# A change to a kernel

A Trainium2 kernel in raw Bass. Each change is traced through the code before it is run; then its result is given, and at the end why.

## The inputs

From the reference program:

~~~python
kernel_name = 'mk_decoder_postln_d2_seqx_r8_7b1a79'
~~~

The reference program's inputs, by name, type and shape:

~~~text
x: float32 [32, 128, 128]
ctx_1024: float32 [32, 77, 128]
fside_Bx16xSxS2_0: float32 [32, 16, 128, 77]
fside_SxS2_0: float32 [128, 77]
mask_BxS2_bf0: bool [32, 77]
L0_attn_wq: float32 [128, 128]
L0_attn_wk: float32 [128, 128]
L0_attn_wv: float32 [128, 128]
L0_attn_wo: float32 [128, 128]
L0_xattn_Wq1: float32 [8, 128, 16]
L0_xattn_Wk1: float32 [8, 128, 16]
L0_xattn_Wv1: float32 [8, 128, 16]
L0_xattn_Wo1: float32 [128, 128]
L0_xattn_Wq2: float32 [8, 128, 16]
L0_xattn_Wk2: float32 [8, 128, 16]
L0_xattn_Wv2: float32 [8, 128, 16]
L0_xattn_Wo2: float32 [128, 128]
L0_xattn_E1: float32 [64, 128]
L0_xattn_D1: float32 [128, 64]
L0_xattn_E2: float32 [64, 128]
L0_xattn_D2: float32 [128, 64]
L0_xattn_g1: float32 [128]
L0_xattn_b1: float32 [128]
L0_xattn_g2: float32 [128]
L0_xattn_b2: float32 [128]
L0_xattn_g3: float32 [128]
L0_xattn_b3: float32 [128]
L0_ffn_router_w: float32 [8, 128]
L0_ffn_router_bias: float32 [8]
L0_ffn_sw1: float32 [128, 256]
L0_ffn_sw3: float32 [128, 256]
L0_ffn_sw2: float32 [256, 128]
L0_ffn_ew1: float32 [8, 128, 128]
L0_ffn_ew2: float32 [8, 128, 128]
L1_attn_ln_w: float32 [128]
L1_attn_ln_b: float32 [128]
L1_attn_W_in: float32 [128, 512]
L1_attn_conv_w: float32 [256, 1, 4]
L1_attn_conv_b: float32 [256]
L1_attn_W_xproj: float32 [256, 40]
L1_attn_W_dt: float32 [8, 256]
L1_attn_b_dt: float32 [256]
L1_attn_A_log: float32 [256, 16]
L1_attn_D_param: float32 [256]
L1_attn_W_out: float32 [256, 128]
L1_xattn_Wq: float32 [128, 128]
L1_xattn_bq: float32 [128]
L1_xattn_Wk: float32 [128, 128]
L1_xattn_bk: float32 [128]
L1_xattn_Wv: float32 [128, 128]
L1_xattn_bv: float32 [128]
L1_xattn_Wo: float32 [128, 128]
L1_xattn_bo: float32 [128]
L1_ffn_gate_W: float32 [8, 128]
L1_ffn_W_gate: float32 [8, 512, 128]
L1_ffn_W_up: float32 [8, 512, 128]
L1_ffn_W_down: float32 [8, 128, 512]
~~~

## The kernel

This version passes the check below. Parts that the changes do not touch are left out, as marked.

~~~python
from contextlib import ExitStack
import concourse.bass as bass
import numpy as np
from concourse import mybir
F32 = mybir.dt.float32
BF16 = mybir.dt.bfloat16
ALU = mybir.AluOpType
ACT = mybir.ActivationFunctionType
AX_X = mybir.AxisListType.X
P = 128
B = 32
D = 128
GB = 4
NG = B // GB
T = GB * P
S2 = 77
EPS = 1e-5
BIG = 1e30
UPTO = 6
class Core:
    def __init__(self, nc, ctx, dram):
        self.nc, self.ctx, self.dram, self.phase = nc, ctx, dram, []
    def sb(self, name, shape, dt=F32, ctx=None):
        return (ctx or self.ctx).enter_context(self.nc.sbuf_tensor(name, shape, dt))
    def sem(self, name):
        return self.ctx.enter_context(self.nc.semaphore(name))
    def sems(self, prefix, names):
        made = {n: self.nc.alloc_semaphore(name=prefix + n) for n in names.split()}
        self.phase += made.values()
        return made
# ... lines 31 to 37 left out
def flat(ap):
    return ap.rearrange("p b d -> p (b d)")
def ln_stats(dve, nc, src, ln, s, n):
    for b in range(GB):
        ins = nc.vector.bn_stats(ln["st"][:, b, :], src[:, b, :])
    dve.drain()
    for b in range(GB):
        ins = nc.vector.bn_aggr(ln["mv"][:, b, :], ln["st"][:, b, :])
# ... lines 46 to 54 left out
        ins = nc.vector.tensor_scalar(out[:, b, :], src[:, b, :], ln["mv"][:, b, 0:1], ln["rs"][:, b:b + 1],
                                      ALU.subtract, ALU.mult)
# ... lines 57 to 60 left out
        ins = nc.vector.scalar_tensor_tensor(out[:, b, :], src[:, b, :], ln["mv"][:, b, 0:1], ln["rs"][:, b:b + 1].to_broadcast([P, D]),
                                             ALU.subtract, ALU.mult)
    ins.then_inc(done, 1)
LN_SEMS = "st mv lv rs"
# ... lines 65 to 68 left out
def pipeline(eng, slot, shift, n, setup, early, prepare, step, end, second=-1):
# ... lines 70 to 94 left out
    with eng.Fori(0, NG // 2 - 1) as k:
        body(k * 2, 0, 2)
        body(k * 2 + 1, 1, 2)
    body(NG - 2, 0, 1)
    body(NG - 1, 1, 0)
def attention(c, tag, cross, W, wsem, wcount, xsem=None, first=None):
    nc, X, PS = c.nc, c.X, c.PS
    H, DH, HG = 16, 8, 4
    KL = S2 if cross else P
    HU = 8
# ... lines 105 to 118 stand in the diff
    E = sb("E", [P, 2, HU, KL])
    PT = sb("PT", [KL, 2, HU, P])
    mx = sb("mx", [P, 2, HU])
    sm = sb("sm", [P, GB * H])
    rr = sb("rr", [P, GB * H])
    rx = sb("rx", [P, GB, D])
    rT = sb("rT", [D, T])
    one = sb("one", [P, 1])
# ... lines 127 to 139 stand in the diff
    def bank(i, rows=P, n=512):
        return PS[0:rows, i, 0:n]
    def scores(gp):
        return PS[:, gp, 0:HG * KL].rearrange("p (j k) -> p j k", j=HG)
    def units(hf):
        return PS[:, 2 * hf:2 * hf + 2, 0:HG * KL].rearrange("p i (j k) -> p i j k", j=HG)
    def schedule(eng, prelude, body):
        prelude()
        with eng.Fori(0, NG // 2 - 1) as i:
            body(i * 2, 0, 2)
            body(i * 2 + 1, 1, 2)
        body(NG - 2, 0, 1)
        body(NG - 1, 1, 0)
    with nc.Block() as block:
        @block.sync
        def _(sp):
            if first is not None:
# ... lines 157 to 179 stand in the diff
            def prelude():
                nc.gpsimd.memset(one[:, :], 1.0).then_inc(s["z"], 1)
                pool.wait_ge(s["z"], 1)
                if xsem is not None:
                    pool.wait_ge(xsem[0], 16)
# ... lines 185 to 194 stand in the diff
                pool.wait_ge(s["xTp"], 1)
                rows(1)
            def body(g, par, left):
                if left:
                    if left == 2:
                        pool.wait_ge(s["xTp"], g + 2)
                        rows(g + 2)
                    keys(g + 1, 1 - par)
                if cross:
                    nc.gpsimd.tensor_tensor(XB[:, :, :], group(c, g), W["bo"][:, :].rearrange("p (o d) -> p o d", o=1).to_broadcast([P, GB, D]), ALU.add).then_inc(s["y2"], 1)
                pool.wait_ge(s["rr"], g + 1)
                nc.gpsimd.tensor_tensor(rx[:, :, :].rearrange("p b (h d) -> p (b h) d", d=DH), rr[:, :].rearrange("p (m o) -> p m o", o=1).to_broadcast([P, GB * H, DH]),
                                        one[:, :].rearrange("p (m o) -> p m o", o=1).to_broadcast([P, GB * H, DH]), ALU.mult).then_inc(s["ex"], 1)
# ... lines 208 to 210 left out
        def _(act):
            def exps(g, u):
                act.wait_ge(s["d"], g * UN + u + 1)
                nc.scalar.activation(E[:, u % 2], DD[:, u % 2], ACT.Exp, scale=SCALE).then_inc(s["e"], 1)
            def x_transposed(g):
                act.wait_ge(s["xTp"], g + 1)
                nc.scalar.copy(xT[:, :], bank(AUX)).then_inc(s["xT"], 1)
            def values(g, par, at=AUX):
                act.wait_ge(s["vp"], g + 1)
                nc.scalar.copy(V[:, par].rearrange("p m (j c) -> p m j c", c=32 + DH)[:, :, :, 0:DH], bank(at).rearrange("p (m j d) -> p m j d", j=HG, d=DH)).then_inc(s["v"], 1)
            def context(g, at=AUX):
                act.wait_ge(s["cTp"], g + 1)
                nc.scalar.copy(flat(cT[:, :, :]), bank(at, D, GB * S2)).then_inc(s["cT"], 1)
            def keys(g):
                act.wait_ge(s["kp"], g * 2 + 1)
                act.wait_ge(s["bd"], g * HG)
                nc.scalar.activation(flat(kT[:, :, :]), bank(AUX, D, GB * S2), ACT.Identity, bias=W["bk"][:, 0:1]).then_inc(s["k"], 1)
# ... lines 228 to 234 stand in the diff
                nc.scalar.activation(flat(kT[:, :, :]), bank(FIRST_K, D, GB * S2), ACT.Identity, bias=W["bk"][:, 0:1]).then_inc(s["k"], 1)
            def slot(g, u, left):
                act.wait_ge(s["ptp"], g * UN + u + 1)
                act.wait_ge(s["o_ready"], g * UN + (u if u else 0))
                nc.scalar.copy(PT[:, u % 2], PS[0:KL, 4:6, :].rearrange("p i (h q) -> p (i h) q", q=P)).then_inc(s["pt"], 1)
                if u + 1 < UN or left:
                    act.wait_ge(s["sm"], g * UN + u)
                    exps(g + (u + 1) // UN, (u + 1) % UN)
            def prelude():
                if first is not None:
# ... lines 245 to 255 stand in the diff
                    act.wait_ge(s["zv"], 1)
                    values(0, 0, FIRST_V)
                exps(0, 0)
                act.wait_ge(s["ptp"], 1)
                nc.scalar.copy(PT[:, 0], PS[0:KL, 4:6, :].rearrange("p i (h q) -> p (i h) q", q=P)).then_inc(s["pt"], 1)
                exps(0, 1)
                x_transposed(1)
            def body(g, par, left):
                for u in range(1, UN):
                    slot(g, u, left)
                    if left:
                        if cross:
# ... lines 268 to 275 left out
                act.wait_ge(s["rTp"], g + 1)
                nc.scalar.copy(rT[:, :], bank(AUX)).then_inc(s["rc"], 1)
# ... lines 278 to 282 left out
        @block.vector
        def _(dve):
            def less_max(g, par, u):
                hf, b = u % 2, u // 2
                at = g * UN + u + 1
                d = DD[:, u % 2].rearrange("p (i j) k -> p i j k", i=2)
                m = mx[:, u % 2, :].rearrange("p (i j) -> p i j", i=2)
                mb = mx[:, u % 2, :].rearrange("p (i j o) -> p i j o", i=2, o=1).to_broadcast([P, 2, HG, KL])
# ... lines 291 to 309 stand in the diff
            def rotate(g, i, at=AUX):
                f4 = W["cos" if i % 2 == 0 else "sin"][:, :].rearrange("p (o k) -> p o k", o=1).to_broadcast([D, GB, P])
                t4 = lambda ap: ap.rearrange("p (b k) -> p b k", b=GB)
                dve.wait_ge(s["kp"], g * 4 + i + 1)
                nc.vector.tensor_tensor(t4(R[:, i, :]), t4(bank(at)), f4, ALU.mult).then_inc(s["rot"], 1)
            def values(g, par, at=AUX):
                dve.wait_ge(s["vp"], g + 1)
                for b in range(GB):
                    ins = nc.vector.tensor_tensor(V[:, par, 4 * b:4 * b + 4].rearrange("p m (j c) -> p m j c", c=32 + DH)[:, :, :, 0:DH],
                                                  PS[0:KL, at, b * D:(b + 1) * D].rearrange("p (m j d) -> p m j d", j=HG, d=DH),
                                                  W["bv"][0:KL, :].rearrange("p (m j d) -> p m j d", j=HG, d=DH), ALU.add)
                ins.then_inc(s["v"], 1)
            def prelude():
                if first is not None:
                    first["dve"](dve)
                nc.vector.memset(V[:, :, :, :], 0.0).then_inc(s["zv"], 1)
# ... lines 326 to 331 stand in the diff
                        rotate(0, i, i)
                    dve.wait_ge(s["rot"], 4)
                    nc.vector.tensor_tensor(QM[:, 0, :], R[:, 2, :], R[:, 3, :], ALU.add).then_inc(s["q"], 1)
                if xsem is not None:
                    dve.wait_ge(xsem[0], 16)
                    dve.wait_ge(xsem[1], 16)
                less_max(0, 0, 0)
                less_max(0, 0, 1)
# ... lines 340 to 344 left out
            def body(g, par, left):
                for u in range(2, UN):
# ... lines 347 to 349 left out
                    else:
                        sums(g, u)
                        dve.wait_ge(s["sm"], g * UN + UN)
                        nc.vector.reciprocal(rr[:, :], sm[:, :]).then_inc(s["rr"], 1)
# ... lines 354 to 362 left out
                dve.wait_ge(s["rc"], g + 1)
                dve.wait_ge(s["o_ready"], g * UN + UN + 1)
                nc.vector.tensor_tensor(oT[:, :], bank(OUT), rT[:, :], ALU.mult).then_inc(s["oT"], 1)
                if left:
                    dve.wait_ge(s["rr"], g + 1)
                    sums(g + 1, 0)
                dve.wait_ge(s["yp"], g + 1)
                if cross:
                    dve.wait_ge(s["y2"], g + 1)
                nc.vector.tensor_tensor(flat(Y[:, :, :]), bank(AUX), flat(XB[:, :, :] if cross else group(c, g)), ALU.add).then_inc(s["yr"], 1)
                dve.wait_ge(s["yr"], g + 1)
# ... lines 374 to 382 left out
        def _(pe):
            def transpose_x(g):
                pe.wait_ge(s["xs"], g + 1)
                for b in range(GB):
                    ins = nc.tensor.transpose(PS[:, AUX, b * P:(b + 1) * P], Xs[:, b, :], c.identf[:, :])
                ins.then_inc(s["xTp"], 1)
            def transpose_context(g, at=AUX):
                pe.wait_ge(s["cs"], g * 16 + 16)
                if at == AUX:
                    pe.wait_ge(s["xT"], g + 1)
                for b in range(GB):
                    ins = nc.tensor.transpose(PS[0:D, at, b * S2:(b + 1) * S2], Cs[:, b, :], c.identf[0:S2, 0:S2])
                ins.then_inc(s["cTp"], 1)
            def project(g, i):
                if cross:
                    if i == 0:
                        pe.wait_ge(s["cT"], g + 1)
                        nc.tensor.matmul(bank(AUX, D, GB * S2), W["wk"][:, :], flat(cT[:, :, :]), start=True, stop=True).then_inc(s["kp"], 1)
                    else:
                        pe.wait_ge(s["k"], g + 1)
                        nc.tensor.matmul(bank(AUX), W["wq"][:, :], xT[:, :], start=True, stop=True).then_inc(s["kp"], 1)
                else:
                    if i == 0:
                        pe.wait_ge(s["xT"], g + 1)
                    else:
                        pe.wait_ge(s["rot"], g * 4 + i)
                    nc.tensor.matmul(bank(AUX), W[("wk", "wkp", "wq", "wqp")[i]][:, :], xT[:, :], start=True, stop=True).then_inc(s["kp"], 1)
            def project_values(g, at=AUX):
                if at == AUX:
                    if cross:
                        pe.wait_ge(s["q"], g + 1)
                    else:
                        pe.wait_ge(s["rot"], g * 4 + 4)
                for b in range(GB):
                    src = cT[:, b, :] if cross else xT[:, b * P:(b + 1) * P]
                    ins = nc.tensor.matmul(PS[0:KL, at, b * D:(b + 1) * D], src, W["wv"][:, :], start=True, stop=True)
                ins.then_inc(s["vp"], 1)
            def score(g, par, u):
# ... lines 421 to 433 stand in the diff
                                               start=False, stop=True)
                ins.then_inc(s["s_ready"], 1)
            def transpose_p(g, u):
                pe.wait_ge(s["e"], g * UN + u + 1)
                for h in range(HU):
                    ins = nc.tensor.transpose(PS[0:KL, 4 + h // 4, (h % 4) * P:(h % 4 + 1) * P], E[:, u % 2, h, :], c.identf[:, :])
                ins.then_inc(s["ptp"], 1)
            def outputs(g, par, u):
                hf, b = u % 2, u // 2
                pe.wait_ge(s["pt"], g * UN + u + 1)
                if u == 0:
                    pe.wait_ge(s["v"], g + 1)
                for h in [i % 2 * HG + i // 2 for i in range(HU)]:
                    gp, j = 2 * hf + h // HG, h % HG
                    ins = nc.tensor.matmul(PS[32 * gp:32 * gp + 32, OUT, b * P:(b + 1) * P], V[:, par, b * 4 + gp, 32 * j:32 * j + 32], PT[:, u % 2, h, :],
                                           start=(j == 0), stop=(j == HG - 1))
                ins.then_inc(s["o_ready"], 1)
            def first_projections():
                pe.wait_ge(wsem, wcount)
                if cross:
                    transpose_context(0, FIRST_V)
                    pe.wait_ge(s["cT"], 1)
                    nc.tensor.matmul(bank(FIRST_K, D, GB * S2), W["wk"][:, :], flat(cT[:, :, :]), start=True, stop=True).then_inc(s["kp"], 1)
                    pe.wait_ge(s["xT"], 1)
                    nc.tensor.matmul(bank(FIRST_Q), W["wq"][:, :], xT[:, :], start=True, stop=True).then_inc(s["kp"], 1)
                    project_values(0, FIRST_V + 1)
                else:
                    pe.wait_ge(s["xT"], 1)
                    for i, w in enumerate(("wk", "wkp", "wq", "wqp")):
                        nc.tensor.matmul(bank(i), W[w][:, :], xT[:, :], start=True, stop=True).then_inc(s["kp"], 1)
# ... lines 464 to 475 left out
            def body(g, par, left):
                for u in range(1, UN):
                    pe.wait_ge(s["pt"], g * UN + u)
# ... lines 479 to 495 left out
                    if u == UN - 1:
                        pe.wait_ge(s["ex"], g + 1)
# ... lines 498 to 501 left out
                        ins.then_inc(s["rTp"], 1)
                    outputs(g, par, u)
                if left:
                    pe.wait_ge(s["pt"], g * UN + UN)
                    transpose_p(g + 1, 0)
                    score(g + 1, 1 - par, 2)
                pe.wait_ge(s["oT"], g + 1)
                for b in range(GB):
                    ins = nc.tensor.matmul(PS[:, AUX, b * D:(b + 1) * D], oT[:, b * P:(b + 1) * P], W["wo"][:, :], start=True, stop=True)
                ins.then_inc(s["yp"], 1)
                if left:
                    outputs(g + 1, 1 - par, 0)
                if left == 2:
                    pe.wait_ge(s["yr"], g + 1)
# ... lines 516 to 520 left out
def linear_attention_block(c, W, wsem, wcount, out):
    nc, X, PS = c.nc, c.X, c.PS
    H, DH, HID = 8, 16, 128
    W8 = 8
    W16 = P // W8
    KL = {1: P, 2: S2}
    LANES = 4
    NI = NG // LANES
    ctx = ExitStack()
    row = lambda ap: ap.rearrange("p (o d) -> p o d", o=1).to_broadcast([P, GB, D])
    bd = lambda ap: ap.rearrange("p (b d) -> p b d", b=GB)
    heads = lambda ap: ap.rearrange("p b (h d) -> p (b h) d", h=H)
    each = lambda ap, n: ap.rearrange("p (m o) -> p m o", o=1).to_broadcast([n, GB * H, DH])
    class Lane:
        def __init__(self, i):
            sb = lambda n, sh, dt=F32: c.sb(f"x{i}_" + n, sh, dt, ctx)
            self.i = i
            self.s = c.sems(f"x{i}_", "cs cTp cT yTp yT q k v vs d e rc pk pq a bda sTp sT bm tt o n "
# ... lines 539 to 542 left out
            self.Cs = sb("Cs", [S2, GB, D])
            self.cT = sb("cT", [D, GB, S2])
            self.DD = sb("DD", [P, 2, GB, D])
            self.E = sb("E", [P, 2, GB, D])
            self.mx = sb("mx", [P, 2, GB * H])
            self.sm = sb("sm", [P, 2, GB * H])
# ... lines 549 to 555 left out
        def bank(self, k, r=P):
            return PS[0:r, 2 * self.i + k, :]
# ... lines 558 to 560 left out
    wp, ws, sm1 = c.sems("x_", "wp ws m1").values()
    own = c.sems("x_", "mx sm z lv ng rs")
# ... lines 563 to 586 left out
    with nc.Block() as block:
        @block.sync
        def _(sp):
            for g in range(NI):
                for L in lanes:
                    if g:
                        sp.wait_ge(L.s["cTp"], g)
                    n = (g * LANES + L.i) * GB
                    sp.dma_start(L.Cs[:, :, :], c.dram["ctx"][:, n:n + GB, :]).then_inc(L.s["cs"], 16)
        @block.gpsimd
        def _(pool):
            def keys(k):
                def stage(L, g):
                    K = KL[k]
                    pool.wait_ge(L.s["rc"], g * 2 + k)
                    nc.gpsimd.tensor_tensor(heads(L.DD[0:K, 1]), heads(L.E[0:K, 1]), each(L.sm[0:K, 1, :], K), ALU.mult).then_inc(L.s["pk"], 1)
                return stage
            def rstd(k):
                def stage(L, g):
                    at = g * 4 + k
                    pool.wait_ge(L.s["mv"], at)
# ... lines 608 to 615 left out
            def setup():
                nc.gpsimd.memset(minus[:, :], -1.0).then_inc(sm1, 1)
                pool.wait_ge(wsem, wcount)
                pool.wait_ge(sm1, 1)
            def shifted(L, g):
                if g:
                    pool.wait_ge(L.s["z2"], g)
                nc.gpsimd.tensor_tensor(L.XB[:, :, :], rows_of(L, g), row(W["b3"][:, :]), ALU.add).then_inc(L.s["xb"], 1)
            run(setup, {"pk": keys, "rstd": rstd}, {"rstd": rstd(3), "outer_rstd": rstd(4)}, [(16, shifted)])
        @block.scalar
        def _(act):
            def setup():
                act.wait_ge(wsem, wcount)
                act.wait_ge(wp, 2)
                nc.scalar.copy(M[:, :, :], PS[:, 0, 0:2 * D].rearrange("p (i d) -> p i d", i=2)).then_inc(ws, 1)
            def context(L, g):
                act.wait_ge(L.s["cTp"], g + 1)
                nc.scalar.copy(flat(L.cT[:, :, :]), L.bank(1)[:, 0:GB * S2]).then_inc(L.s["cT"], 1)
            def y_transposed(k):
                def stage(L, g):
                    act.wait_ge(L.s["yTp"], g * 3 + k)
                    if k == 1:
                        nc.scalar.copy(L.YT[:, :].rearrange("p (b w a) -> p b w a", b=GB, w=W8), L.bank(0).rearrange("p (b a w) -> p b w a", b=GB, w=W8)).then_inc(L.s["yT"], 1)
                    elif k == 2:
                        nc.scalar.activation(L.YT[:, :].rearrange("p (b w a) -> p b w a", b=GB, w=W8), L.bank(0).rearrange("p (b a w) -> p b w a", b=GB, w=W8),
                                             ACT.Identity, scale=W["g1"][:, 0:1], bias=W["b1"][:, 0:1]).then_inc(L.s["yT"], 1)
                        nc.scalar.activation(L.hs[:, :], L.bank(0), ACT.Identity, scale=W["g1"][:, 0:1], bias=W["b1"][:, 0:1]).then_inc(L.s["yN"], 1)
                    else:
                        nc.scalar.activation(L.YT[:, :], L.bank(0), ACT.Identity, scale=W["g2"][:, 0:1], bias=W["b2"][:, 0:1]).then_inc(L.s["yT"], 1)
                return stage
            def values(k):
                def stage(L, g):
                    act.wait_ge(L.s["v"], g * 2 + k)
                    nc.scalar.copy(flat(L.V[0:KL[k], :, :]), L.bank(1, KL[k])).then_inc(L.s["vs"], 1)
# ... lines 650 to 681 left out
        def _(dve):
# ... lines 683 to 687 left out
                    nc.vector.tensor_reduce(L.mx[0:n, i, :], src, AX_X, ALU.max).then_inc(own["mx"], 1)
# ... lines 689 to 691 left out
            def sums(k):
                def stage(L, g):
                    K = KL[k]
                    for i, n in ((0, P), (1, K)):
                        dve.wait_ge(L.s["e"], g * 4 + (2 * k + i - 1))
                        nc.vector.tensor_reduce(L.mx[0:n, i, :], heads(L.E[0:n, i]), AX_X, ALU.add).then_inc(own["sm"], 1)
                        at = tick("sm")
# ... lines 699 to 846 left out
def top2(dve, nc, sel, t, s, base):
    n = sel.shape[1]
    idx = t["idx"][:, :].rearrange("p (o e) -> p o e", o=1).to_broadcast([P, n, 8])
    bc = lambda ap: ap.rearrange("p (n o) -> p n o", o=1).to_broadcast([P, n, 8])
    at = 0
# ... lines 852 to 865 left out
def routed_ffn(c, W, wsem, wcount, out):
    nc, X, PS = c.nc, c.X, c.PS
    NE, SC = 8, 2
# ... lines 869 to 872 left out
    ctx = ExitStack()
    sb = lambda n, sh, dt=F32: c.sb("f_" + n, sh, dt, ctx)
    Xs = sb("Xs", [P, GB, D])
    xT = sb("xT", [D, 2, T])
# ... lines 877 to 889 left out
    bank = lambda i, r=P: PS[0:r, i, :]
    bc = lambda ap: ap.rearrange("p (n o) -> p n o", o=1).to_broadcast([P, GB, NE])
# ... lines 892 to 900 left out
                nc.gpsimd.tensor_copy(Xs[:, :, :], group(c, g)).then_inc(s["xs"], 1)
# ... lines 902 to 1025 left out
def state_space(c, W, wsem, wcount, out):
    nc, X, PS = c.nc, c.X, c.PS
    CH, NS, DC = 2, 16, 4
    NI = NS * CH
    ND = 4
# ... lines 1031 to 1034 left out
    ctx = ExitStack()
    sb = lambda n, sh, dt=F32: c.sb("m_" + n, sh, dt, ctx)
# ... lines 1037 to 1055 left out
    Cs = sb("Cs", [P, ND, T])
    hC = sb("hC", [P, ND, T])
    ln, iln = c.ln, {k: (c.sb("m_i" + k, v.shape, F32, ctx) if k not in ("half", "eps") else v) for k, v in c.ln.items()}
    bank = lambda i, r=P: PS[0:r, i, :]
# ... lines 1060 to 1342 left out
def sinkhorn_ffn(c, W, wsem, wcount, out):
    nc, X, PS = c.nc, c.X, c.PS
    NE, F, ITERS, SK_EPS = 8, 512, 20, 0.05
    RUNS = [range(k, min(k + 4, ITERS)) for k in range(1, ITERS, 4)]
    FC = F // P
    K2, QM = 2 * B, 16
# ... lines 1349 to 1355 left out
    ctx = ExitStack()
    sb = lambda n, sh, dt=F32: c.sb("e_" + n, sh, dt, ctx)
# ... lines 1358 to 1369 left out
    cm, cs, cl = sb("cm", [P, NE]), sb("cs", [P, NE]), sb("cl", [P, NE])
# ... lines 1371 to 1374 left out
        W[n] = sb("w_" + n, sh, dt)
# ... lines 1376 to 1391 left out
    xT = sb("xT", [D, 2, P])
# ... lines 1393 to 1401 left out
    bank = lambda i, r=P: PS[0:r, i, :]
# ... lines 1403 to 1409 left out
    with nc.Block() as block:
# ... lines 1411 to 1526 left out
        def _(dve):
# ... lines 1528 to 1548 left out
            nc.vector.tensor_tensor(LA[:, :, :], LA[:, :, :], cols(PS[:, SINK, 0:NE]), ALU.subtract).then_inc(s["cd"], 1)
            dve.wait_ge(s["ce"], 1)
            nc.vector.tensor_reduce(cs[:, :], byexp(E[:, :, :]), AX_X, ALU.add).then_inc(s["cs"], 1)
            dve.wait_ge(s["cl"], 1)
            nc.vector.tensor_tensor(LA[:, :, :], LA[:, :, :], cols(cl[:, :]), ALU.subtract).then_inc(s["ca"], 1)
            ec = 0
            for n, run in enumerate(RUNS):
                for k in run:
                    start, end = k == run[0], k == run[-1]
                    if start:
                        for h, bs in enumerate(HALVES):
                            dve.wait_ge(s["re"], 2 * n + h + 3)
                            nc.vector.tensor_reduce(rs[:, bs], E[:, bs, :], AX_X, ALU.add).then_inc(s["rs"], 1)
                    else:
                        dve.wait_ge(s["ec"], ec)
                        nc.vector.tensor_reduce(rs[:, :], E[:, :, :], AX_X, ALU.add).then_inc(s["rs"], 2)
# ... lines 1565 to 1569 left out
                    nc.vector.tensor_reduce(cs[:, :], byexp(E[:, :, :]), AX_X, ALU.add).then_inc(s["cs"], 1)
# ... lines 1571 to 1592 left out
            nc.vector.tensor_scalar(LA[:, :, :], E[:, :, :], float(np.finfo(np.float32).tiny), None, ALU.is_ge).then_inc(s["w"], 1)
# ... lines 1594 to 1597 left out
            nc.vector.tensor_tensor(Mb[:, :, :], t["oh1"][:, :, :], t["oh2"][:, :, :], ALU.add).then_inc(s["mb"], 1)
            dve.wait_ge(s["rk"], 1)
            dve.wait_ge(s["wl"], 96)
            at = 0
            def step(ins):
# ... lines 1603 to 1605 left out
                dve.wait_ge(s["v"], at)
# ... lines 1607 to 1625 left out
            for q in range(K2 // QM):
# ... lines 1627 to 1629 left out
                nc.vector.tensor_scalar(RT[:, m, 0, :], OT[:, m, :], W["row"][:, 0:1], None, ALU.mult).then_inc(s["ot"], 1)
                nc.vector.tensor_tensor(RT[:, m, 1, :], OT[:, m, :], each(iota[:, RY + q * QM:RY + q * QM + QM], NT), ALU.mult).then_inc(s["ot"], 1)
# ... lines 1632 to 1635 left out
            dve.wait_ge(s["rr"], 1)
# ... lines 1637 to 1640 left out
            def x_copy(i):
                dve.wait_ge(s["xT"], i + 1)
                if i >= 2:
                    dve.wait_ge(s["gu"], 2 * (i - 1))
                nc.vector.tensor_copy(xT[:, i % 2, :], PS[:, XTB[i % 2], 0:P]).then_inc(s["xTc"], 1)
# ... lines 1646 to 1663 left out
            for g in range(NG):
# ... lines 1665 to 1674 left out
                nc.vector.tensor_tensor(flat(acc), flat(acc), flat(Y1[:, g % RB, 1]), ALU.add).then_inc(s["a2"], 1)
# ... lines 1676 to 1680 left out
        def _(pe):
            pe.wait_ge(wsem, wcount)
            def transposed(g):
# ... lines 1684 to 1687 left out
                ins.then_inc(s["xTp"], 1)
# ... lines 1689 to 1699 left out
            nc.tensor.transpose(PS[0:NE, SINK, 0:P], cm[:, :], c.identf[:, :]).then_inc(s["cT"], 1)
            pe.wait_ge(s["dg"], 1)
            nc.tensor.matmul(PS[:, SINK, 0:NE], W["ones"][0:NE, :], dg[:, :], start=True, stop=True).then_inc(s["gM"], 1)
            for k in range(ITERS):
                pe.wait_ge(s["cs"], k + 1)
# ... lines 1705 to 1708 left out
                nc.tensor.matmul(PS[:, SINK, 0:NE], W["ones"][:, :], cs[:, :], start=True, stop=True).then_inc(s["ct"], 1)
            pe.wait_ge(s["wl"], 96)
            pe.wait_ge(s["mb"], 1)
            counts = Mb[:, :, :].rearrange("p b e -> p (b e)")
            nc.tensor.matmul(PS[:, RANK, 0:B * NE], W["tri"][:, :], counts, start=True, stop=True)
            nc.tensor.matmul(PS[:, TOTAL, 0:B * NE], W["onesb"][:, :], counts, start=True, stop=True).then_inc(s["rk"], 1)
            for m in range(K2):
                if m % QM == 0:
                    pe.wait_ge(s["os"], m // QM + 1)
                    pe.wait_ge(s["ot"], 2 * (m // QM) + 2)
                ins = nc.tensor.matmul(PS[:, IDS, 0:2 * NT], OS[:, m, :], RT[:, m, :, :].rearrange("p i n -> p (i n)"), start=(m == 0), stop=(m == K2 - 1))
            ins.then_inc(s["rr"], 1)
# ... lines 1721 to 1723 left out
            def x_transposed(i):
# ... lines 1725 to 1727 left out
                nc.tensor.transpose(PS[:, XTB[i % 2], 0:P], XG[:, i % RG, :], c.identf[:, :]).then_inc(s["xT"], 1)
# ... lines 1729 to 1753 left out
    c.end_phase(ctx)
PHASES[6] = sinkhorn_ffn
def plan_weights():
    return {
        1: {"wq": [D, D], "wqp": [D, D], "wk": [D, D], "wkp": [D, D], "wv": [D, D], "wo": [D, D],
            "cos": [D, P], "sin": [D, P], "hmask": [D, 4], "cmask": ([P, P], BF16)},
        2: {"wq1": [D, D], "wkv1": [D, 2, D], "wo1": [D, 2, 2, D], "wq2": [D, D], "wkv2": [D, 2, D], "wo2": [D, 2, 2, D],
            "e1": [64, D], "d1": [64, D], "e2": [64, D], "d2": [64, D], "bdm": [D, D], "qmask": ([P, D], BF16),
            "g1": [D, 1], "b1": [D, 1], "g2": [D, 1], "b2": [D, 1], "g3": [P, D], "b3": [P, D]},
        3: {"rw": [D, 8], "rb": [P, 8], "idx": [P, 8], "sw1": [D, 256], "sw3": [D, 256], "sw2": [P, 2, D], "ew1": [D, 8, P], "ew2": [P, 8, D]},
# ... lines 1764 to 1770 stand in the diff
    return {"onesb": ([P, P], BF16), "tri": ([P, P], BF16), "iota": ([P, P], F32), "row": ([P, 1], F32), "spare": ([P, 71], F32), "again": ([P, 256], F32),
            "wd": ([P, 32, D], F32)}
def program(nc, dram, out):
    ctx = ExitStack()
    with ctx:
        c = Core(nc, ctx, dram)
        c.X = c.sb("X", [P, B, D])
        c.identf = c.sb("identf", [P, P])
        c.identb = c.sb("identb", [P, P], BF16)
        c.ln = {"st": c.sb("ln_st", [P, GB, 6]), "mv": c.sb("ln_mv", [P, GB, 2]), "lv": c.sb("ln_lv", [P, GB]),
# ... lines 1781 to 1786 stand in the diff
        for ph, ws in plan.items():
            Ws[ph] = {}
            for n, sh in ws.items():
                sh, dt = sh if isinstance(sh, tuple) else (sh, F32)
                Ws[ph][n] = c.sb(f"w{ph}_{n}", sh, dt)
            sem[ph] = c.sem(f"weights{ph}")
            count[ph] = 16 * len(ws)
        s_x, s_rest = c.sem("x_loaded"), c.sem("x_rest_loaded")
# ... lines 1795 to 1797 left out
        def load(sp, ph):
            for n, t in Ws[ph].items():
                full = tuple(slice(None) for _ in t.shape)
                sp.dma_start(t[full], dram[f"w{ph}_{n}"]).then_inc(sem[ph], 16)
        def first_load(eng, *names):
            for n in names:
                eng.dma_start(Ws[1][n][:, :], dram[f"w1_{n}"]).then_inc(sem[1], 16)
        def first_sp(sp):
            sp.dma_start(c.X[:, 0:GB, :], dram["x"][:, 0:GB, :]).then_inc(s_x, 16)
            first_load(sp, "wk", "wq", "cos", "hmask", "wv", "wo")
            sp.dma_start(c.X[:, GB:B, :], dram["x"][:, GB:B, :]).then_inc(s_rest, 16)
            for ph in list(plan)[1:]:
                load(sp, ph)
        def first_act(act):
            nc.scalar.dma_start(c.identf[:, :], dram["identf"]).then_inc(s_identity, 16)
            first_load(nc.scalar, "wkp", "wqp", "sin", "cmask")
            nc.scalar.dma_start(c.identb[:, :], dram["identb"]).then_inc(sem[1], 16)
# ... lines 1815 to 1822 left out
        attention(c, "a_", False, Ws[1], sem[1], count[1], (s_x, s_rest), {"sp": first_sp, "act": first_act, "dve": first_dve, "pe": first_pe})
# ... lines 1824 to 1826 left out
        if UPTO < 6:
            s_out = c.sem("stored")
            with nc.Block() as block:
                @block.sync
                def _(sp):
                    sp.dma_start(out.rearrange("b p d -> p b d"), c.X[:, :, :]).then_inc(s_out, 16)
                    sp.wait_ge(s_out, 16)
def layout(a):
    f = np.float32
    bf = mybir.dt.np(BF16)
    w = {}
    w["x"] = a["x"].transpose(1, 0, 2)
    w["ctx"] = a["ctx_1024"].transpose(1, 0, 2)
    w["identf"] = np.eye(P, dtype=f)
    w["identb"] = np.eye(P).astype(bf)
    swap = np.arange(D) ^ 1
    w["w1_wq"], w["w1_wk"], w["w1_wv"], w["w1_wo"] = (a["L0_attn_" + n].T for n in ("wq", "wk", "wv", "wo"))
    w["w1_wqp"], w["w1_wkp"] = a["L0_attn_wq"].T[:, swap], a["L0_attn_wk"].T[:, swap]
    freqs = (f(1.0) / f(10000.0) ** (np.arange(0, 8, 2, dtype=f) / f(8))).astype(f)
    ang = np.outer(np.arange(P, dtype=f), freqs).astype(f)
    i = (np.arange(D) % 8) // 2
# ... lines 1848 to 1854 stand in the diff
    for k in (1, 2):
        w[f"w2_wq{k}"] = head(a[f"L0_xattn_Wq{k}"])
        w[f"w2_wkv{k}"] = np.stack([head(a[f"L0_xattn_Wk{k}"]), head(a[f"L0_xattn_Wv{k}"])], 1)
        wo = a[f"L0_xattn_Wo{k}"].T.reshape(4, 2, 16, D)
        z = np.zeros((4, 2, 16, 2, 2, D), f)
        for hl in (0, 1):
            for t in (0, 1):
                z[:, hl, :, hl, t, :] = wo[:, t]
        w[f"w2_wo{k}"] = z.reshape(D, 2, 2, D)
    w["w2_e1"], w["w2_e2"] = a["L0_xattn_E1"], a["L0_xattn_E2"]
    w["w2_d1"], w["w2_d2"] = a["L0_xattn_D1"].T, a["L0_xattn_D2"].T
# ... lines 1866 to 1881 left out
    w["w4_wdt"] = np.concatenate([np.zeros((96, 256), f), a["L1_attn_W_dt"]], 0)
    w["w4_cwr"] = np.tile(a["L1_attn_conv_w"][:, 0, :].T[None], (D, 1, 1))
    w["w4_cb"], w["w4_bdt"], w["w4_dp"] = (ch(a["L1_attn_" + n])[:, :, 0] for n in ("conv_b", "b_dt", "D_param"))
    w["w4_alog"], w["w4_wout"] = ch(a["L1_attn_A_log"]), ch(a["L1_attn_W_out"])
    wx = ch(a["L1_attn_W_xproj"])
    w["w4_wxb"] = np.concatenate([np.tile(wx[:, :, 8:40], (1, 1, 3)), wx[:, :, 0:8]], 2)
    w["w4_sel"] = (np.arange(96)[:, None] % 32 == np.arange(32)[None, :]).astype(bf)
    for n in ("q", "k", "v", "o"):
# ... lines 1890 to 1897 stand in the diff
    w["w6_onesb"], w["w6_tri"] = np.ones((P, P)).astype(bf), (np.arange(P)[:, None] < np.arange(P)[None, :]).astype(bf)
    w["w6_iota"], w["w6_row"] = np.tile(np.arange(P, dtype=f), (P, 1)), np.arange(P, dtype=f)[:, None]
    w["w6_spare"] = w["w6_row"] + P * (np.arange(71, dtype=f) % 8)[None, :]
    w["w6_again"] = np.tile((np.arange(256) % B != 0).astype(f), (P, 1))
    return w
def kernel(**inputs):
    import concourse.bacc as _bacc
    from concourse.bass_utils import run_bass_kernel_spmd as _run
    a = {k: np.asarray(v) for k, v in inputs.items()}
    lay = layout(a)
    need = ["x", "ctx", "identf", "identb"] + [f"w{ph}_{n}" for ph, ws in plan_weights().items() for n in ws] + ["w4_cwr"] + [f"w6_{n}" for n in late_weights()] + ["w6_wgu"]
    nc = _bacc.Bacc("TRN2", target_bir_lowering=False, num_devices=1)
    arrays, dram = {}, {}
    for name in need:
        v = np.ascontiguousarray(lay[name])
        arrays[f"in_{name}"] = v
        dram[name] = nc.dram_tensor(f"in_{name}", v.shape, mybir.dt.from_np(v.dtype), kind="ExternalInput").ap()
# ... lines 1915 to 1918 left out
~~~

## The check

Each version is built for the chip and then run in the instruction-level simulator with its race detector on. The run must end, and the outputs must be finite and agree with the reference within bounds. A version can fail by a data race, a semaphore race, a deadlock, NaN or inf, wrong values, a read of memory that it has not written, or a refusal by the build. The simulator fills memory that was never written with NaN and refuses most reads of bytes that still belong to an earlier tile.

## Change 1, to the kernel above

~~~diff
--- before.py
+++ after.py
@@ -105,14 +105,14 @@
     UN = 2 * GB
     VB = HG * (32 + DH)
     SCALE = DH ** -0.5
-    s = c.sems(tag, "xs xTp xT kp rot q k bd vp v z zv s_ready mx ma d e sm rr ex rTp ptp pt o_ready oT yp yr y2 xw cs cTp cT am rc amg " + LN_SEMS)
+    s = c.sems(tag, "xs xTp xT kp rot q k bd vp v z zv s_ready mx ma d e sm rr ex rTp ptp pt o_ready oT yp yr y2 xw cs cTp cT rc qf bf pf pw pd " + LN_SEMS)
     ctx = ExitStack()
     sb = lambda n, sh, dt=F32: c.sb(tag + n, sh, dt, ctx)
     Xs = sb("Xs", [P, GB, D])
     xT = sb("xT", [D, T])
     QM = sb("QM", [D, 2, 4, T] if cross else [D, 2, T])
     kT = sb("kT", [D, GB, KL])
-    BD = sb("BD", [D, 2, HG, GB, KL])
+    BD = sb("BD", [D, 2, 4, HG, GB, KL] if cross else [D, 2, HG, GB, KL])
     V = sb("V", [KL, 2, GB * 4, VB])
     R = sb("R", [D, 4, T])
     DD = sb("DD", [P, 2, HU, KL])
@@ -127,13 +127,10 @@
     oT = sb("oT", [D, T])
     Y = sb("Y", [P, GB, D])
     if cross:
-        bqm = sb("bqm", [D, 4])
         XB = sb("XB", [P, GB, D])
         Cs = sb("Cs", [S2, GB, D])
         cT = sb("cT", [D, GB, S2])
-        am8 = sb("am8", [P, S2])
-        padr = sb("padr", [P, B, S2])
-        am = sb("am", [P, 2, GB, S2])
+        padf = sb("padf", [B, S2])
     ln = c.ln
     AUX, OUT = 7, 6
     FIRST_K, FIRST_Q, FIRST_V = 0, 1, 4
@@ -157,23 +154,39 @@
                 first["sp"](sp)
             if cross:
                 sp.dma_start(Cs[:, :, :], c.dram["ctx"][:, 0:GB, :]).then_inc(s["cs"], 16)
-                with sp.Fori(1, NG) as g:
+                sp.wait_ge(s["pf"], 1)
+                sp.dma_start(c.PAD[:, :], padf[:, :]).then_inc(s["pw"], 16)
+                sp.wait_ge(s["pw"], 16)
+                sp.wait_ge(s["bf"], 8)
+                for g in range(1, NG + 1):
                     sp.wait_ge(s["cTp"], g)
-                    sp.dma_start(Cs[:, :, :], c.dram["ctx"][:, bass.ds(g * GB, GB), :]).then_inc(s["cs"], 16)
+                    if g < NG:
+                        sp.dma_start(Cs[:, :, :], c.dram["ctx"][:, g * GB:(g + 1) * GB, :]).then_inc(s["cs"], 16)
+                    for row, gps in ((32, slice(0, 1)), (0, slice(1, 4))):
+                        pads = c.PAD[(g - 1) * GB:g * GB, :].rearrange("b k -> (b k)").rearrange("(o n) -> o n", o=1).to_broadcast([(gps.stop - gps.start) * HG, GB * KL])
+                        sp.dma_start(BD[row:row + 1, (g - 1) % 2, gps, :, :, :].rearrange("p g j b k -> p (g j) (b k)"), pads.rearrange("(o m) n -> o m n", o=1)).then_inc(s["pd"], 16)
+        def mask_rows(copy, par):
+            copy(QM[:, par].rearrange("p g (b q) -> p g b q", b=GB), W["qc"][:, :, :].rearrange("p g (o q) -> p g o q", o=1).to_broadcast([D, 4, GB, P])).then_inc(s["qf"], 1)
         @block.gpsimd
         def _(pool):
             def rows(g):
                 nc.gpsimd.tensor_copy(Xs[:, :, :], group(c, g)).then_inc(s["xs"], 1)
             def keys(g, par, with_q=True):
                 if cross:
-                    nc.gpsimd.tensor_tensor(am[:, par], padr[:, bass.ds(g * GB, GB), :], am8[:, :].rearrange("p (o k) -> p o k", o=1).to_broadcast([P, GB, S2]), ALU.add).then_inc(s["amg"], 1)
                     pool.wait_ge(s["k"], g + 1)
+                    for gp in range(4):
+                        r = slice(32 * gp, 32 * gp + 32)
+                        if isinstance(g, int) and g == 0:
+                            pool.wait_ge(s["bf"], gp + 1)
+                        nc.gpsimd.tensor_tensor(BD[r, par, gp].rearrange("p j b k -> p j (b k)"), flat(kT[r, :, :]).rearrange("p (o n) -> p o n", o=1).to_broadcast([32, HG, GB * KL]),
+                                                W["hmask"][r, :].rearrange("p (j o) -> p j o", o=1).to_broadcast([32, HG, GB * KL]), ALU.mult).then_inc(s["bd"], 1)
+                        pool.wait_ge(s["bd"], g * HG + gp + 1)
                 else:
                     pool.wait_ge(s["rot"], g * 4 + 2)
                     nc.gpsimd.tensor_tensor(flat(kT[:, :, :]), R[:, 0, :], R[:, 1, :], ALU.add).then_inc(s["k"], 1)
                     pool.wait_ge(s["k"], g + 1)
-                for j in range(HG):
-                    nc.gpsimd.tensor_tensor(flat(BD[:, par, j]), flat(kT[:, :, :]), W["hmask"][:, j:j + 1].to_broadcast([D, GB * KL]), ALU.mult).then_inc(s["bd"], 1)
+                    for j in range(HG):
+                        nc.gpsimd.tensor_tensor(flat(BD[:, par, j]), flat(kT[:, :, :]), W["hmask"][:, j:j + 1].to_broadcast([D, GB * KL]), ALU.mult).then_inc(s["bd"], 1)
                 if not cross and with_q:
                     pool.wait_ge(s["rot"], g * 4 + 4)
                     nc.gpsimd.tensor_tensor(QM[:, par, :], R[:, 2, :], R[:, 3, :], ALU.add).then_inc(s["q"], 1)
@@ -185,10 +198,8 @@
                 rows(0)
                 pool.wait_ge(wsem, wcount)
                 if cross:
-                    nc.gpsimd.tensor_scalar(am8[:, :], W["amask"][:, :], float(np.sqrt(DH)), 0.0, ALU.mult, ALU.add).then_inc(s["am"], 1)
-                    nc.gpsimd.tensor_scalar(padr[:, :, :], W["pad"][:, :, :], -BIG, 0.0, ALU.mult, ALU.add).then_inc(s["am"], 1)
-                    nc.gpsimd.tensor_tensor(bqm[:, :], W["gmask"][:, :], W["bq"][:, :].to_broadcast([D, 4]), ALU.mult).then_inc(s["am"], 1)
-                    pool.wait_ge(s["am"], 2)
+                    nc.gpsimd.tensor_scalar(padf[:, :], W["pad"][:, :], -BIG, 0.0, ALU.mult, ALU.add).then_inc(s["pf"], 1)
+                    mask_rows(nc.gpsimd.tensor_copy, 1)
                 keys(0, 0, with_q=False)
                 if xsem is not None:
                     pool.wait_ge(xsem[1], 16)
@@ -228,7 +239,8 @@
             def queries(g, par, at=AUX):
                 act.wait_ge(s["kp"], g * 2 + 2)
                 for gp in range(4):
-                    ins = nc.scalar.activation(QM[:, par, gp, :], bank(at), ACT.Identity, scale=W["gmask"][:, gp:gp + 1], bias=bqm[:, gp:gp + 1])
+                    r = slice(32 * gp, 32 * gp + 32)
+                    ins = nc.scalar.activation(QM[r, par, gp, :], PS[r, at, :], ACT.Identity, bias=W["bq"][r, 0:1])
                 ins.then_inc(s["q"], 1)
             def first_keys():
                 act.wait_ge(s["kp"], 1)
@@ -245,11 +257,14 @@
                     first["act"](act)
                 nc.scalar.preload_act_table_set("exp_and_others")
                 act.sem_inc(s["o_ready"], 1)
+                if cross:
+                    act.wait_ge(wsem, wcount)
+                    mask_rows(nc.scalar.copy, 0)
                 x_transposed(0)
                 act.wait_ge(wsem, wcount)
                 if cross:
                     context(0, FIRST_V)
-                    act.wait_ge(s["am"], 3)
+                    act.wait_ge(s["qf"], 2)
                     first_keys()
                     queries(0, 0, FIRST_Q)
                 else:
@@ -291,19 +306,9 @@
                 dve.wait_ge(s["s_ready"], at)
                 if not (isinstance(g, int) and g == 0 and u < 2):
                     dve.wait_ge(s["e"], at - 2)
-                if cross:
-                    if u == 0:
-                        dve.wait_ge(s["amg"], g + 1)
-                    amb = am[:, par, b, :].rearrange("p (i j k) -> p i j k", i=1, j=1).to_broadcast([P, 2, HG, KL])
-                    nc.vector.tensor_tensor(d, units(hf), amb, ALU.add).then_inc(s["ma"], 1)
-                    dve.wait_ge(s["ma"], at)
-                    nc.vector.tensor_reduce(m, d, AX_X, ALU.max).then_inc(s["mx"], 1)
-                    dve.wait_ge(s["mx"], at)
-                    nc.vector.tensor_tensor(d, d, mb, ALU.subtract).then_inc(s["d"], 1)
-                else:
-                    nc.vector.tensor_reduce(m, units(hf), AX_X, ALU.max).then_inc(s["mx"], 1)
-                    dve.wait_ge(s["mx"], at)
-                    nc.vector.tensor_tensor(d, units(hf), mb, ALU.subtract).then_inc(s["d"], 1)
+                nc.vector.tensor_reduce(m, units(hf), AX_X, ALU.max).then_inc(s["mx"], 1)
+                dve.wait_ge(s["mx"], at)
+                nc.vector.tensor_tensor(d, units(hf), mb, ALU.subtract).then_inc(s["d"], 1)
             def sums(g, u):
                 dve.wait_ge(s["e"], g * UN + u + 1)
                 nc.vector.tensor_reduce(sm[:, u * HU:(u + 1) * HU], E[:, u % 2], AX_X, ALU.add).then_inc(s["sm"], 1)
@@ -326,6 +331,9 @@
                 dve.wait_ge(s["zv"], 1)
                 dve.wait_ge(wsem, wcount)
                 if cross:
+                    for par in range(2):
+                        for gp in range(4):
+                            nc.vector.tensor_copy(BD[:, par, gp].rearrange("p j b k -> p (j b) k"), W["bc"][:, gp, :].rearrange("p (o k) -> p o k", o=1).to_broadcast([D, HG * GB, KL])).then_inc(s["bf"], 1)
                     values(0, 0, FIRST_V + 1)
                 else:
                     for i in range(4):
@@ -421,13 +429,17 @@
                 hf, b = u % 2, u // 2
                 if u == 0:
                     pe.wait_ge(s["q"], g + 1)
+                    pe.wait_ge(s["bd"], g * HG + (2 if cross else HG))
+                    if cross:
+                        pe.wait_ge(s["pd"], g * 32 + 32)
+                if cross and u == 1:
                     pe.wait_ge(s["bd"], g * HG + HG)
                 if not (isinstance(g, int) and g == 0 and u < 2):
                     pe.wait_ge(s["d"], g * UN + u - 1)
                 for gp in (2 * hf, 2 * hf + 1):
                     r = slice(0, D) if cross else slice(32 * gp, 32 * gp + 32)
                     q = QM[r, par, gp, b * P:(b + 1) * P] if cross else QM[r, par, b * P:(b + 1) * P]
-                    ins = nc.tensor.matmul(scores(gp), q, BD[r, par, :, b, :], start=True, stop=cross)
+                    ins = nc.tensor.matmul(scores(gp), q, BD[r, par, gp, :, b, :] if cross else BD[r, par, :, b, :], start=True, stop=cross)
                 if not cross:
                     for gp in (2 * hf, 2 * hf + 1):
                         ins = nc.tensor.matmul(scores(gp), c.identb[:, :], W["cmask"][:, :].rearrange("p (o k) -> p o k", o=1).to_broadcast([P, HG, P]),
@@ -1764,7 +1776,7 @@
         4: {"lnw": [D, 1], "lnb": [D, 1], "win": [D, 512], "cb": [P, 2], "wxb": [P, 2, 104], "wdt": [104, 256],
             "bdt": [P, 2], "alog": [P, 2, 16], "dp": [P, 2], "wout": [P, 2, D], "sel": ([96, 32], BF16)},
         5: {"wq": [D, D], "wk": [D, D], "wv": [D, D], "wo": [D, D], "bq": [D, 1], "bk": [D, 1], "bv": [P, D], "bo": [P, D],
-            "hmask": [D, 4], "gmask": [D, 4], "amask": [P, S2], "pad": ([P, B, S2], mybir.dt.uint8)},
+            "hmask": [D, 4], "qc": [D, 4, P], "bc": [D, 4, S2], "pad": ([B, S2], mybir.dt.uint8)},
         6: {"gw": [D, 8], "idx": [P, 8], "ones": [P, P]},
     }
 def late_weights():
@@ -1781,6 +1793,7 @@
                 "rs": c.sb("ln_rs", [P, GB]), "half": c.sb("ln_half", [P, GB]), "eps": c.sb("ln_eps", [P, GB])}
         c.PS = ctx.enter_context(nc.psum_tensor("PS", [P, 8, 512], F32))
         rows = P * (2 * B + 8)
+        c.PAD = nc.dram_tensor("key_padding", (B, S2), F32).ap()
         c.XD, c.YD = (nc.dram_tensor(n, (rows, D), F32).ap() for n in ("token_rows", "expert_rows"))
         plan = {ph: ws for ph, ws in plan_weights().items() if ph <= UPTO}
         Ws, sem, count = {}, {}, {}
@@ -1848,7 +1861,6 @@
     w["w1_cos"] = np.cos(ang)[:, i].T.astype(f)
     w["w1_sin"] = (np.sin(ang)[:, i].T * np.where(np.arange(D) % 2, 1, -1)[:, None]).astype(f)
     w["w1_hmask"] = (np.arange(D)[:, None] % 32 // 8 == np.arange(4)[None, :]).astype(f)
-    w["w5_gmask"] = (np.arange(D)[:, None] // 32 == np.arange(4)[None, :]).astype(f)
     w["w1_cmask"] = np.where(np.arange(P)[None, :] > np.arange(P)[:, None], -BIG, 0.0).astype(bf)
     order = np.array([4 * (i % 2) + i // 2 for i in range(8)])
     head = lambda m: m[order].transpose(1, 0, 2).reshape(D, D)
@@ -1890,8 +1902,13 @@
         w["w5_w" + n] = a["L1_xattn_W" + n].T
     w["w5_bq"], w["w5_bk"] = a["L1_xattn_bq"][:, None], a["L1_xattn_bk"][:, None]
     w["w5_bv"], w["w5_bo"] = np.tile(a["L1_xattn_bv"], (P, 1)), np.tile(a["L1_xattn_bo"], (P, 1))
-    w["w5_hmask"], w["w5_amask"] = w["w1_hmask"], a["fside_SxS2_0"]
-    w["w5_pad"] = np.broadcast_to(a["mask_BxS2_bf0"][None], (P, B, S2))
+    w["w5_hmask"], w["w5_pad"] = w["w1_hmask"], a["mask_BxS2_bf0"]
+    w["w5_qc"], w["w5_bc"] = np.zeros((D, 4, P), f), np.zeros((D, 4, S2), f)
+    for gp in range(4):
+        free = np.array([r for r in range(D) if r // 32 != gp])
+        w["w5_qc"][free[0], gp] = 1.0
+        w["w5_qc"][free[1:1 + S2], gp] = a["fside_SxS2_0"].T
+        w["w5_bc"][free[1:1 + S2], gp, np.arange(S2)] = np.sqrt(f(8))
     w["w6_gw"], w["w6_idx"], w["w6_ones"] = a["L1_ffn_gate_W"].T, w["w3_idx"], np.ones((P, P), f)
     w["w6_wgu"] = np.stack([a["L1_ffn_W_" + n].transpose(0, 2, 1) for n in ("gate", "up")], 2)
     w["w6_wd"] = a["L1_ffn_W_down"].transpose(2, 0, 1).reshape(4, P, 8, D).transpose(1, 2, 0, 3).reshape(P, 32, D)
~~~

### Trace

1. Hunks in order.
- Semaphores: `am`, `amg` go; `qf bf pf pw pd` come.
- `BD` for cross becomes `[D, 2, 4, HG, GB, KL]`.
- `bqm am8 padr am` go; `padf [B, S2]` comes.
- SP: the `Fori` becomes a Python loop, g = 1..8; `padf` goes to DRAM `c.PAD`; two DMAs per trip write `BD` row 32 (gp 0) and row 0 (gp 1..3), each adding 16 to `pd`. `mask_rows` fills `QM[:, par]` from `qc`, +1 on `qf`.
- Pool `keys`: four 32-partition writes `BD[r, par, gp]`, waits on `bf` and `bd`.
- Pool prelude: `padf`, `pf`, `mask_rows(…, 1)`.
- ACT `queries`: 32-partition writes `QM[r, par, gp]`.
- ACT prelude: `mask_rows(…, 0)`, wait `qf >= 2`.
- DVE `less_max`: the mask add and the `amg`, `ma` waits go.
- DVE prelude: eight copies `bc` to `BD`, `bf` reaches 8.
- PE `score`: waits on `bd` and `pd`, operand `BD[r, par, gp, :, b, :]`.
- Weights `qc`, `bc`, `pad [B, S2]`; `c.PAD`; host layout.

2. Space. New `BD`: 2·4·4·4·77·4 = 39,424 B per partition, against 9,856 B. Added: `padf` 308, `qc` 2,048, `bc` 1,232. Removed: `padr` 9,856, `am` 2,464, `am8` 308, `bqm` 16, `amask` 308, `gmask` 16, `pad` 2,464 down to 77. Net growth is about 17.8 KB. Tiles of other phases are left out, so those phases' totals cannot be formed.

3. Values. For gp 0, `free` is rows 32..127: row 32 has `qc` = 1, rows 33..109 hold `amask.T`, and `bc` holds √8 on the diagonal. For gp 1..3, `free[0]` = 0, which matches `(0, slice(1, 4))`. For gp 1 the 77 rows are 1..31 and 64..109, none in 32..63. The score is q·k + pad[b,k] + √8·amask[q,k], the same sum as the old `am`. `bc` is zero on rows of group gp, and Pool overwrites those rows. `queries` adds `bq[r]` on those rows alone, as the old `gmask` scale did. The arithmetic agrees.

4. `QM` and `qf`. Does `queries(0, 0)` collide with the fill? `qf >= 2` needs both fills complete, ACT's for par 0 and Pool's for par 1, and ACT waits on it before `first_keys`. All later `queries` follow. PE reads after `s["q"]`. Closed by `act.wait_ge(s["qf"], 2)`.

5. `bf`. DVE completes par 0, gp 0..3 (1..4), then par 1 (5..8); the DVE queue is in order. Pool at g = 0 waits `bf >= gp + 1`, exactly its slab. For `keys(1, 1)`, g is not 0, so no `bf` wait is printed; it waits `k >= 2`, ACT's `keys(1)`, which lies in ACT's body after `exps(0, 0)`. That waited `d >= 1`, raised by DVE's `less_max(0, 0, 0)`, issued after all eight copies. The chain orders it. SP waits `bf >= 8` directly.

6. `padf` to `PAD`. Pool writes `padf` after `wsem`; SP waits `pf >= 1`, stores, waits `pw >= 16`, then reads `PAD`. Write precedes read. The source broadcast has an outer count of 1 and repeats only on the source side, which the Trainium skill, DMA: Bandwidth & Descriptors, allows; the destination names each element once, in one partition. Row 32 of gp 0 and row 0 of gp 1..3 are disjoint from Pool's rows.

7. `bd`. Pool adds four per group. `score` at u = 0 waits `g*4 + 2` (gp 0, 1) and at u = 1 `g*4 + 4` (gp 2, 3), matching `(2*hf, 2*hf + 1)`. ACT's `keys` still waits `bd >= g*HG`. Each Pool write is followed by its own wait, so the values are unambiguous.

8. `pd` by hand. Trip g serves group g − 1, after `cTp >= g`.
- Trip 1: `cTp >= 1`; DMAs A1, B1 write par 0, rows of group 0. PE waits `pd >= 32` at `score(0, 0, 0)`.
- Trip 2: `cTp >= 2`; A2, B2 write par 1. PE waits 64.
- Trip 3: `cTp >= 3`; A3, B3 write par 0 again, group 2. PE waits 96.
- Trip 8: `cTp >= 8`; par 1, group 7; total 256 = 7·32 + 32. The final count agrees, and `cTp` reaches 8 with eight groups.

9. Can `pd >= 32` be met with only part landed? A1 and B1 share the semaphore with no wait between them, but 32 is their full sum. Can A2 be in flight too? SP issues it after `cTp >= 2`, raised by `transpose_context(1)`. That call waits `xT >= 2` (g + 1 with `at == AUX`), raised by ACT's `x_transposed(1)`, after `exps(0, 0)` and so after `score(0, 0, 0)` passed its `pd` wait. In general `transpose_context(g + 1)` needs `xT >= g + 2`; the PE body shows `score(g + 1, 1 - par, 2)` and the `left == 2` tail at the end of body g, so the scores u = 0, 1 of group g + 1 are issued earlier in that body. With single buffers `xT` and `cT`, `transpose_context(g + 2)` follows group g + 1's projections. Whether it also follows `score(g + 1, …, 0)` is decided in lines 479 to 495 and 516 to 520, which are left out.

10. Overwrite of `BD` pad rows. Trip 3 writes par 0, last read by `score(0, 0, u)` up to u = 7. `score(1, ·, 2)` ends body 0, so scores run about two to three units ahead, and u = 7 of group 0 is issued within body 0. `transpose_context(2)` needs `xT >= 3`, which follows `transpose_x(2)`; the printed tail `if left == 2: pe.wait_ge(s["yr"], g + 1)` stands at the end of body 0 before the omitted lines, and Pool's `rows(g + 2)` feeds that place. So `cTp >= 3` is raised by a PE instruction issued in body 1 or at the end of body 0, after all group 0 scores. The Trainium skill, PSUM — Partial Sum Buffer, states that matmuls start and complete in program order, and a transpose is a matmul. The write follows the reads.

11. Step 9 again, by dependency. In body g, ACT runs keys and queries for group g + 1 inside its u loop, so `transpose_context(g + 1)` is in body g, while `score(g, ·, 0)` was issued in body g − 1 or the prelude, before the printed `score(g, ·, 2)`. Thus `cTp >= g + 2` comes after PE passed `pd >= 32g + 32`. No later increments can fill that wait.

12. Deadlock. `pd >= 32` needs `cTp >= 1`, `pf`, `bf >= 8`: none depends on `score`. For group g + 1, trip g + 2 needs `cTp >= g + 2`, raised before that group's keys exist. `cs` DMAs keep their old order. No cycle.

13. Removed waits. `amg`, `ma`, `am` guarded removed tiles only. `less_max` keeps `s_ready`, `e`, `mx`. The operand starts 0, 32, 64, 96 are equal for both Pool inputs and for ACT's input, output and bias. `kT` reuse stays under `bd >= g*HG`.

14. Weighing. No fault is certain. The riskiest access is the pad-row DMA into `BD[row, (g - 1) % 2]`, ordered after the earlier scores by `sp.wait_ge(s["cTp"], g)` and before the next by `pe.wait_ge(s["pd"], g * 32 + 32)`. Remaining risks are SBUF growth of 17.8 KB and the shared `pd`. The forecast is a pass.

Verdict before the run: it passes the check (chance of passing: 66 in 100).

### Result

The version passed the check.

## Why change 1 passed

A near version failed with a data race:

~~~text
RaceCondition: Serialization hazard (Pool instruction with Q7 core 0 reading SBUF partitions 32-47 then Pool instruction with Q7 core 2 reading SBUF partitions 32-47): the earlier instruction is Pool instruction #617 and engine Pool is only synchronized with Pool instructions through #615 when the current instruction issues; two Q7 cores both reading, or both writing, the same 16 SBUF partitions at the same time can corrupt data and hang the Pool engine (seen on trn2 hardware). Make the Pool engine wait for the earlier instruction's completion before it issues the current one.
Earlier instruction:
[cut]
~~~

From that version to this one:

~~~diff
--- before.py
+++ after.py
@@ -181,4 +181,5 @@
                         nc.gpsimd.tensor_tensor(BD[r, par, gp].rearrange("p j b k -> p j (b k)"), flat(kT[r, :, :]).rearrange("p (o n) -> p o n", o=1).to_broadcast([32, HG, GB * KL]),
                                                 W["hmask"][r, :].rearrange("p (j o) -> p j o", o=1).to_broadcast([32, HG, GB * KL]), ALU.mult).then_inc(s["bd"], 1)
+                        pool.wait_ge(s["bd"], g * HG + gp + 1)
                 else:
                     pool.wait_ge(s["rot"], g * 4 + 2)
~~~

The weak place is Pool's new loop in `keys`. It issues four `tensor_tensor` writes on `r = slice(32 * gp, 32 * gp + 32)` among full-height Pool instructions.

The deciding rule comes from the message: two Q7 cores must not both read, or both write, the same 16 partitions at once. Cores count from the operand's start partition. For gp 1 (start 32), core 0 reads partitions 32-47. In an instruction starting at 0, core 2 reads them. The Trainium skill, GPSIMD Engine Reference, adds that consecutive Pool instructions are no barrier between cores.

The later instruction is not named. Likely #615 is `mask_rows(nc.gpsimd.tensor_copy, 1)`, known complete through `qf >= 2` and then `k >= 1`. Then #617 is gp 1 of `keys(0, 0, with_q=False)`, and the later one is `rows(1)`. The wait before `rows(1)`, on `xTp >= 1`, says nothing about `bd`.

`pool.wait_ge(s["bd"], g * HG + gp + 1)` closes this. At g = 0 it waits for 1, 2, 3, 4, so all four slices have completed before `rows(1)` issues. In `body`, the wait after gp 0 likely also separates `rows(g + 2)` from the start-32 slice. The self-attention writes span all `D` partitions from 0, so each core keeps its partitions. On a chip: not run.

The trace in hindsight. The pass was reached without the Q7-core hazard. Step 7 noted that each Pool write has its own `bd` wait but read it only as semaphore bookkeeping. Step 13 compared operand starts within one instruction, not between neighbouring Pool instructions. Step 14 ranked the pad-row DMA riskiest.

Step 13 is false in "`amg`, `ma`, `am` guarded removed tiles only": `ma` ordered the add into `d`, a view of `DD`, which stays; only that write goes.

Steps 5, 9, 10, 11 and 12 rested on left-out ACT and PE bodies. The result settles the SBUF growth. It also shows no race on `pd` or the `BD` pad rows in the simulator only.

To carry over. When a change gives Pool instructions operands that start at a partition other than 0, work out which Q7 core touches which 16 partitions in each one and in its Pool neighbours.
